# A change to a kernel

A Trainium2 kernel in Tile. Each change is traced through the code before it is run; then its result is given, and at the end why.

## The inputs

From the reference program:

~~~python
kernel_name = 'mk_sandwich_d1_jaxref_r2_48c96b'
~~~

The reference program's inputs, by name, type and shape:

~~~text
L0_attn_r: float32 [8, 2048, 512]
L0_attn_B_re: float32 [64]
L0_attn_B_im: float32 [64]
L0_attn_C_re: float32 [512, 64]
L0_attn_C_im: float32 [512, 64]
L0_attn_P_re: float32 [64]
L0_attn_P_im: float32 [64]
L0_attn_Q_re: float32 [64]
L0_attn_Q_im: float32 [64]
L0_attn_diag_re: float32 [64]
L0_attn_diag_im: float32 [64]
L0_attn_step: float32 [1]
L0_attn_D: float32 [1]
L0_ffn_wf: float32 [512, 512]
L0_ffn_uf: float32 [512, 512]
L0_ffn_bf: float32 [512]
L0_ffn_wi: float32 [512, 512]
L0_ffn_ui: float32 [512, 512]
L0_ffn_bi: float32 [512]
L0_ffn_wc: float32 [512, 512]
L0_ffn_uc: float32 [512, 512]
L0_ffn_bc: float32 [512]
L0_ffn_wo: float32 [512, 512]
L0_ffn_uo: float32 [512, 512]
L0_ffn_bo: float32 [512]
L0_ffn_in_c: float32 [512]
~~~

## The kernel

This version passes the check below. Parts that the changes do not touch are left out, as marked.

~~~python
import math
from contextlib import ExitStack
import numpy as np
import concourse.bass as bass
import concourse.tile as tile
from concourse import mybir
from concourse._compat import with_exitstack
F16 = mybir.dt.float16
F32 = mybir.dt.float32
I32 = mybir.dt.int32
AF = mybir.ActivationFunctionType
ALU = mybir.AluOpType
AX = mybir.AxisListType
PSUM = bass.MemoryType.PSUM
DRAM = bass.MemoryType.DRAM
P = 128
L = 2048
H = 512
NB = 8
NS = 64
NJ = L // P
G = 32
NG = H // G
GB = G * NB
HS = 16
EPS = 1e-5
SC = 32.0
SW = 64.0
LEV = 7
TCKW = dict(schedule_with_timeline_sim=True)
KT = H // P
JF = 4
QC = 4
BP = 2 * P
NQB = NJ // QC
FA11, FA12, FN22, FS1, FS2, FS3, FS4 = range(7)
FB11, FB22, FB21, FT1, FT3, FT2, FT4 = range(7)
UX, UY, UV, UZ = range(4)
FIRST = (((FA11, FB11, UX), (FS2, FT2, UY)), ((FS1, FT1, UV), (FS3, FT3, UZ)))
THEN = ((FA12, FB21, UX), (FN22, FT4, UZ), (FS4, FB22, UV))
ND1 = 3
ND = (2, 2, 3, 3, 3, 3) + (5,) * 10
QRE, QIM, B1, B2, P1, P2, LRE, LIM, STEP, DD = range(10)
@with_exitstack
def s4_gated_block(ctx, tc, a, dbg=None):
    nc = tc.nc
    V, S, T, Q = nc.vector, nc.scalar, nc.tensor, nc.gpsimd
    dma = nc.sync.dma_start
    const = ctx.enter_context(tc.tile_pool(name="const", bufs=1))
    dram = ctx.enter_context(tc.tile_pool(name="dram", bufs=1, space=DRAM))
    kpad = dram.tile([2, H // HS, 2 * P, HS], F16, name="kpad")
    y_d = dram.tile([NJ, P, H // HS, NB, HS], F32, name="y_d")
    x1_d = dram.tile([NJ, P, NB, H], F32, name="x1_d")
    z_d = dram.tile([NJ, P, NB, H], F32, name="z_d")
    u_d = dram.tile([NJ, P, H], F32, name="u_d")
    wf_d = dram.tile([7, P, 2, 7, 2, BP], F16, name="wf_d")
    uo_d = dram.tile([KT, P, 2, H], F16, name="uo_d")
    cst = const.tile([P, 2 * P + 3 * NJ + 2], F32, name="cst")
    dma(out=cst, in_=a["consts"])
# ... lines 60 to 67 left out
    kp = kctx.enter_context(tc.tile_pool(name="kp", bufs=1))
    pcol = kp.tile([P, 10], F32, name="pcol")
    dma(out=pcol, in_=a["pcol"])
    def col(i):
        return pcol[:, i : i + 1]
    at16 = kp.tile([P, 2, P], F16, name="at16")
    bm16 = kp.tile([P, 2, P], F16, name="bm16")
    aps = kp.tile([P, LEV + 1, 2, P], F16, name="aps")
    ch16 = kp.tile([P, 2, H], F16, name="ch16")
    unsc = const.tile([P, 1], F32, name="unsc")
    def split(hi, lo, src):
        S.activation(hi, src, AF.Copy)
        V.tensor_tensor(lo, src, hi, ALU.subtract)
    nhalf = const.tile([P, NB], F32, name="nhalf")
    V.memset(nhalf, -0.5)
    mu1 = kp.tile([P, NJ, NB], F32, name="mu1")
    rs1 = kp.tile([P, NJ, NB], F32, name="rs1")
    cb = kctx.enter_context(tc.tile_pool(name="cb", bufs=2))
    ectx, mctx, rctx, pctx = ExitStack(), ExitStack(), ExitStack(), ExitStack()
    ce = ectx.enter_context(tc.tile_pool(name="ce", bufs=1))
    cm = mctx.enter_context(tc.tile_pool(name="cm", bufs=1))
    cr = rctx.enter_context(tc.tile_pool(name="cr", bufs=2))
    xp = pctx.enter_context(tc.tile_pool(name="xs", bufs=2, side="right"))
    pm_ = kctx.enter_context(tc.tile_pool(name="pm", bufs=2, space=PSUM))
    with ExitStack() as sctx:
        sp = sctx.enter_context(tc.tile_pool(name="setup", bufs=1, side="right"))
        ps = sctx.enter_context(tc.tile_pool(name="setup_ps", bufs=2, space=PSUM))
        lamb = sp.tile([P, 2 * NS], F32, name="lamb")
        dma(out=lamb, in_=a["lamb"])
        prow = sp.tile([2, 3, 2, NS], F32, name="prow")
        dma(out=prow, in_=a["prow"])
        sg2 = sp.tile([2, 2], F32, name="sg2")
        dma(out=sg2, in_=a["sg2"])
        NQ = NJ
        dri = cb.tile([P, 2, NQ, NS], F32, name="dri", tag="m", bufs=4)
        ck = cb.tile([P, 3, H], F32, name="ck", tag="t0", bufs=3)
        craw, cs, kk = ck[:, 0], ck[:, 1], ck[:, 2]
        khz = cb.tile([P, 3, H], F16, name="khz", tag="t0", bufs=3)
# ... lines 106 to 110 left out
        stc = sp.tile([P, 1], F32, name="stc")
        V.tensor_scalar(stc, col(STEP), 1e-6, None, ALU.max)
        hs = sp.tile([P, 1], F32, name="hs")
        V.tensor_scalar(hs, stc, 0.5, None, ALU.mult)
        rhs_ = sp.tile([P, 1], F32, name="rhs_")
# ... lines 116 to 119 left out
        sth = sp.tile([P, NQ], F32, name="sth")
# ... lines 121 to 125 left out
        dss = cb.tile([P, 2, NQ, NS], F32, name="dss", tag="m", bufs=4)
# ... lines 127 to 131 left out
        dcat = cb.tile([P, NQ, 2, NS], F32, name="dcat", tag="m", bufs=4)
        Q.tensor_tensor(dcat[:, :, 0, :], dre, dsq, ALU.mult)
        V.tensor_tensor(dcat[:, :, 1, :], dim, dsq, ALU.mult)
        wc = sp.tile([P, 4], F32, name="wc")
        tw = sp.tile([P, 1], F32, name="tw")
        sb2 = sp.tile([P, 1], F32, name="sb2")
# ... lines 138 to 142 left out
        dT = cb.tile([P, NQ, P], F32, name="dT", tag="m", bufs=4)
        for q in range(0, NQ, 4):
            ptr = ps.tile([P, 4, P], F32, name="ptr")
# ... lines 146 to 148 left out
        pk = ps.tile([P, NQ, 4], F32, name="pk", tag="ptr")
        for q in range(NQ):
            T.matmul(pk[:, q, :], lhsT=dT[:, q, :], rhs=wc, start=True, stop=True)
        def cinv(out, z, n, tag):
            w = z.shape[-1]
            sq = sp.tile([n, 2, w], F32, name="sq" + tag)
            V.tensor_tensor(sq, z, z, ALU.mult)
            den = sp.tile([n, w], F32, name="den" + tag)
            V.tensor_tensor(den, sq[:, 0, :], sq[:, 1, :], ALU.add)
            V.reciprocal(den, den)
            V.tensor_tensor(out[:, 0, :], z[:, 0, :], den, ALU.mult)
            V.scalar_tensor_tensor(out[:, 1, :], z[:, 1, :], -1.0, den, ALU.mult, ALU.mult)
        def cmul(out, x, y, n, tag):
            w = x.shape[-1]
            t1 = sp.tile([n, 2, w], F32, name="t1" + tag, tag=f"t1_{n}_{w}")
            t2 = sp.tile([n, 2, w], F32, name="t2" + tag, tag=f"t2_{n}_{w}")
            V.tensor_tensor(t1, x, y, ALU.mult)
            V.tensor_tensor(out[:, 0, :], t1[:, 0, :], t1[:, 1, :], ALU.subtract)
            V.tensor_tensor(t2[:, 0, :], x[:, 0, :], y[:, 1, :], ALU.mult)
            V.tensor_tensor(t2[:, 1, :], x[:, 1, :], y[:, 0, :], ALU.mult)
            V.tensor_tensor(out[:, 1, :], t2[:, 0, :], t2[:, 1, :], ALU.add)
        kc = sp.tile([P, NQ, 4], F32, name="kc")
        V.tensor_tensor(kc, pk, ccos[:, :, None].to_broadcast([P, NQ, 4]), ALU.mult)
        kd = sp.tile([P, 2, NQ], F32, name="kd")
        V.tensor_scalar(kd[:, 0, :], kc[:, :, 2], 1.0, None, ALU.add)
        V.tensor_copy(kd[:, 1, :], kc[:, :, 3])
        kn = sp.tile([P, 2, NQ], F32, name="kn")
        V.tensor_copy(kn, kc[:, :, 0:2].rearrange("p q c -> p c q"))
        ki = sp.tile([P, 2, NQ], F32, name="ki")
        cinv(ki, kd, P, "h")
        kap = sp.tile([P, 2, NQ], F32, name="kap")
        cmul(kap, kn, ki, P, "i")
        e2i = sp.tile([P, 2, NQ], F32, name="e2i")
        V.tensor_copy(e2i, cst[:, 2 * P : 2 * P + 2 * NJ].rearrange("p (c q) -> p c q", c=2))
        ek = sp.tile([P, 2, NQ], F32, name="ek")
        cmul(ek, kap, e2i, P, "j")
        r8 = sp.tile([P, NQ, 8], F32, name="r8")
# ... lines 186 to 191 left out
        psum_s = ps.tile([8, 2 * NS], F32, name="psum_s", tag="ptr")
        for q in range(NQ):
            T.matmul(psum_s, lhsT=r8[:, q, :], rhs=dcat[:, q].rearrange("p c n -> p (c n)"), start=(q == 0), stop=(q == NQ - 1))
        s8 = sp.tile([8, 2, 2, NS], F32, name="s8")
        V.tensor_copy(s8, psum_s.rearrange("p (c n) -> p c n", c=2)[:, :, None, :].to_broadcast([8, 2, 2, NS]))
        psw = ps.tile([P, P], F32, name="pt")
        for c in range(2):
            T.matmul(psw[:, 0:4], lhsT=s8[:, c].rearrange("p d n -> p (d n)"), rhs=ident[0:8, 4 * c : 4 * c + 4], start=(c == 0), stop=(c == 1))
        cf = sp.tile([P, 4], F32, name="cf")
# ... lines 201 to 204 left out
        wprod = sp.tile([P, 4], F32, name="wprod")
        V.tensor_tensor(wprod, psw[:, 0:4], cf, ALU.mult)
        sq16 = cb.tile([P, 16, P], F32, name="sq16", tag="t0", bufs=3)
        vv = sq16[:, LEV + 1]
        V.tensor_reduce(vv[:, 0:1], wprod, AX.X, ALU.add)
        pq = sp.tile([2, 2, 2, NS], F32, name="pq")
# ... lines 211 to 214 left out
        one_m = sp.tile([2, 2, NS], F32, name="one_m")
        hneg = sp.tile([P, 1], F32, name="hneg")
# ... lines 217 to 219 left out
        dgr = sp.tile([2, 2, NS], F32, name="dgr")
        cinv(dgr, one_m, 2, "a")
        dgp = sp.tile([2, 2, NS], F32, name="dgp")
        cmul(dgp, dgr, pq[:, 0], 2, "b")
        bv = sp.tile([2, 2, NS], F32, name="bv")
        cmul(bv, dgr, pq[:, 1], 2, "c")
        qdp = sp.tile([2, 2, NS], F32, name="qdp")
        cmul(qdp, dgp, pq[:, 1], 2, "d")
        ssum = sp.tile([2, 2, 1], F32, name="ssum")
        V.tensor_reduce(ssum, qdp, AX.X, ALU.add)
        s1 = sp.tile([2, 2, 1], F32, name="s1")
        V.tensor_scalar(s1[:, 0, :], ssum[:, 0, :], hs[0:2], 1.0, ALU.mult, ALU.add)
        V.tensor_scalar(s1[:, 1, :], ssum[:, 1, :], hs[0:2], None, ALU.mult)
        s1i = sp.tile([2, 2, 1], F32, name="s1i")
        cinv(s1i, s1, 2, "e")
        V.tensor_scalar(s1i, s1i, stc[0:2], -1.0, ALU.mult, ALU.mult)
        av = sp.tile([2, 2, NS], F32, name="av")
        tav = sp.tile([2, 2, NS], F32, name="tav")
# ... lines 238 to 242 left out
        omc = sp.tile([P, 2, 1], F32, name="omc")
        V.tensor_scalar(omc[:, 0, :], col(LRE), hneg, 1.0, ALU.mult, ALU.add)
        V.tensor_scalar(omc[:, 1, :], col(LIM), hneg, None, ALU.mult)
        dgc = sp.tile([P, 2, 1], F32, name="dgc")
        cinv(dgc, omc, P, "f")
        lc = sp.tile([P, 2, 1], F32, name="lc")
        V.tensor_scalar(lc[:, 0, :], col(LRE), stc, None, ALU.mult)
        V.tensor_scalar(lc[:, 1, :], col(LIM), stc, None, ALU.mult)
        dge = sp.tile([P, 2, 1], F32, name="dge")
        cmul(dge, dgc, lc, P, "g")
        ndge = sp.tile([P, 1], F32, name="ndge")
        V.tensor_scalar(ndge, dge[:, 1, :], -1.0, None, ALU.mult)
        def et(name):
            return sp.tile([P, P], F32, name=name, bufs=2)
        e, etr, atr = et("e"), et("etr"), sq16[:, 0]
        atrs = [atr]
        pe = ps.tile([P, P], F32, name="pe")
        T.matmul(pe, lhsT=av.rearrange("p c n -> p (c n)"), rhs=bv.rearrange("p c n -> p (c n)"), start=True, stop=True)
        pt = ps.tile([P, P], F32, name="pt")
# ... lines 262 to 267 left out
        def keep_a(lv, e):
            af = et("af")
            Q.tensor_tensor(af, e, ident, ALU.add)
            split(aps[:, lv, 0, :], aps[:, lv, 1, :], af)
        def double_v(lv, atr):
            n = 1 << lv
            pv = ps.tile([P, P], F32, name="pe")
            T.matmul(pv[:, 0:n], lhsT=atr, rhs=vv[:, 0:n], start=True, stop=True)
            V.tensor_copy(vv[:, n : 2 * n], pv[:, 0:n])
        keep_a(0, e)
        for lv in range(1, LEV + 1):
            pe = ps.tile([P, P], F32, name="pe")
            T.matmul(pe, lhsT=atr, rhs=e, start=True, stop=True)
            pt = ps.tile([P, P], F32, name="pt")
# ... lines 282 to 291 left out
        mx = sp.tile([P, 2], F32, name="mx")
# ... lines 293 to 296 left out
        mxx = sp.tile([P, 1], F32, name="mxx")
        V.tensor_tensor(mxx, mx[:, 0:1], mx[:, 1:2], ALU.max)
        V.tensor_scalar(mxx, mxx, 1e-30, None, ALU.max)
        pm = ps.tile([P, P], F32, name="pt")
        T.transpose(pm[0:1, :], mxx, ident)
        mrow = sp.tile([1, P], F32, name="mrow")
        V.tensor_reduce(mrow[:, 0:1], pm[0:1, :], AX.X, ALU.max)
        orow = sp.tile([1, P], F32, name="orow")
        V.memset(orow, 1.0)
        pm2 = ps.tile([P, P], F32, name="pe")
        T.matmul(pm2[:, 0:1], lhsT=orow, rhs=mrow[:, 0:1], start=True, stop=True)
        mall = sp.tile([P, 1], F32, name="mall")
        V.tensor_copy(mall, pm2[:, 0:1])
        V.tensor_scalar(mall.bitcast(I32), mall.bitcast(I32), 0x7F800000, None, ALU.bitwise_and)
        svi = sp.tile([P, 1], I32, name="svi")
# ... lines 312 to 316 left out
        pb = ps.tile([P, P], F32, name="pt")
# ... lines 318 to 321 left out
        pkk = ps.tile([P, H], F32, name="ptr")
        T.matmul(pkk, lhsT=vs, rhs=cs, start=True, stop=True)
        V.tensor_copy(kk, pkk)
        dsc = sp.tile([P, 1], F32, name="dsc")
# ... lines 326 to 330 left out
    WORDER = (0, 1, 2, 4, 5, 6, 3)
    wjob = {}
    def weight_pieces(w, i):
        sc = SW if w in (0, 1, 2, 3) else SW / 2
        def halves(dst, src, scale):
            S.activation(dst[0], src, AF.Copy, scale=scale)
            V.scalar_tensor_tensor(dst[1], src, scale, dst[0], ALU.mult, ALU.subtract)
        def load():
            wl = wjob[w, i] = FJ.tile([P, 2, H], F32, name="wl")
            dma(out=wl, in_=a["wt"][w].rearrange("(a k) p m -> p k a m", a=2)[:, i])
        def sums(part):
            wl = wjob[w, i]
            a11, a21, a12 = wl[:, 0, 0:BP], wl[:, 0, BP:], wl[:, 1, 0:BP]
            if part == 0:
                ws = wjob["s", w, i] = FJ.tile([P, 4, BP], F32, name="ws")
                V.tensor_tensor(ws[:, 0], a21, wl[:, 1, BP:], ALU.add)
                V.tensor_tensor(ws[:, 2], a11, a21, ALU.subtract)
            else:
                ws = wjob["s", w, i]
                V.tensor_tensor(ws[:, 1], ws[:, 0], a11, ALU.subtract)
                V.tensor_tensor(ws[:, 3], a12, ws[:, 1], ALU.subtract)
        def plain():
            wl = wjob.pop((w, i))
            wr = FJ.tile([P, 3, 2, BP], F16, name="wr")
            halves((wr[:, 0:2, 0], wr[:, 0:2, 1]), wl[:, :, 0:BP], sc)
            halves((wr[:, 2, 0], wr[:, 2, 1]), wl[:, 1, BP:], -sc)
            dma(out=wf_d[WORDER.index(w), :, i, 0:3], in_=wr)
        def summed():
            ws = wjob.pop(("s", w, i))
            wq = FJ.tile([P, 4, 2, BP], F16, name="wq")
            halves((wq[:, :, 0], wq[:, :, 1]), ws, sc)
            dma(out=wf_d[WORDER.index(w), :, i, 3:7], in_=wq)
        return load, lambda: sums(0), lambda: sums(1), plain, summed
    def out_pieces(i):
        def load():
            wl = wjob[7, i] = FJ.tile([P, 2, H], F32, name="wl")
            dma(out=wl, in_=a["wt"][7, 2 * i : 2 * i + 2].rearrange("k p m -> p k m"))
        def split_():
            wl = wjob.pop((7, i))
            wq = FJ.tile([P, 2, 2, H], F16, name="wq")
            S.activation(wq[:, :, 0], wl, AF.Copy, scale=SW / 2)
            V.scalar_tensor_tensor(wq[:, :, 1], wl, SW / 2, wq[:, :, 0], ALU.mult, ALU.subtract)
            dma(out=uo_d[2 * i : 2 * i + 2].rearrange("k p a m -> p k a m"), in_=wq)
        return load, lambda: None, lambda: None, lambda: None, split_
    def first_piece(gt, m):
        un = FJ.tile([P, H], F32, name="un")
        dma(out=un, in_=a["un"][gt, m])
        V.scalar_tensor_tensor(un, un, 1.0, c0r, ALU.mult, ALU.mult, accum_out=puc[:, gt, m : m + 1])
    def mm3(out, w, x, start=True, stop=True):
        T.matmul(out, lhsT=w(0), rhs=x(0), start=start, stop=False)
        T.matmul(out, lhsT=w(1), rhs=x(0), start=False, stop=False)
        T.matmul(out, lhsT=w(0), rhs=x(1), start=False, stop=stop)
    def lnstat(src, tag):
        n = len(src)
        st = FE.tile([P, n, 6], F32, name="st" + tag)
        mv = FE.tile([P, n, 2], F32, name="mv" + tag, bufs=2)
        rs = FE.tile([P, n], F32, name="rs" + tag, bufs=2)
        for i, v in enumerate(src):
            V.bn_stats(st[:, i], v)
        for i in range(n):
            V.bn_aggr(mv[:, i], st[:, i])
        V.tensor_scalar(rs, mv[:, :, 1], EPS, None, ALU.add)
        return n, mv, rs, tag
    def lnscale(s_, neg=True):
        n, mv, rs, tag = s_
        Q.tensor_tensor(rs, rs, nhalf[:, 0:n], ALU.pow)
        mu = mv[:, :, 0]
        if neg:
            mu = FE.tile([P, n], F32, name="nm" + tag, bufs=2)
            Q.tensor_tensor(mu, mv[:, :, 0], rs, ALU.mult)
            Q.tensor_scalar(mu, mu, -1.0, None, ALU.mult)
        return [(mu[:, i : i + 1], rs[:, i : i + 1]) for i in range(n)]
    xfs = {}
    def forms(q, t, i, xa, pt):
# ... lines 405 to 407 left out
        if i == 0:
            xfs[q, t] = (FT if t % 2 else FE).tile([P, 7, 2, 2, BP], F16, name="xf")
        xf, cs = xfs[q, t], slice(i * P, (i + 1) * P)
        b1 = FJ.tile([P, 2, 2, P], F32, name="b1", tag="un")
        ts = FJ.tile([P, 4, 2, P], F32, name="ts", tag="ws")
# ... lines 413 to 420 left out
    SE = H // HS - 4
    def early_tiles():
        ya = early["y"] = [cb.tile([P, 2, H // HS, 2, HS], F32, name="ya", tag="m", bufs=4) for _ in range(2)]
        xa = cb.tile([P, 2, 2, H], F32, name="xra", tag="t0", bufs=3)
        xb = FJ.tile([P, 2, H], F32, name="xr", tag="wl"), FE.tile([P, 2, H], F32, name="xrb", tag="y")
        for cj in range(QC):
            early[cj] = ya[cj % 2][:, cj // 2], xb[cj // 2] if cj % 2 else xa[:, cj // 2]
        for cj in (0, 2, 1, 3):
            dma(out=early[cj][1], in_=a["r"][0:2, cj * P : (cj + 1) * P].rearrange("t p h -> p t h"))
            dma(out=early[cj][0][:, 0:SE], in_=y_d[cj, :, 0:SE, 0:2])
    def early_y(sl, y):
        v = y.rearrange("p (c b) h -> p c b h", b=NB)
        for i in range(2):
            Q.tensor_copy(early["y"][i][:, :, sl], v[:, i:QC:2, 0:2])
    def early_row(t, parts=(0, 1)):
        st = early.setdefault(("st", t), {})
        def stat(cj):
# ... lines 438 to 440 left out
            else:
                sa = st.pop((cj, "a"))
                mv = FE.tile([P, 1, 2], F32, name="mvy", bufs=2)
                rs = FE.tile([P, 1], F32, name="rsy", bufs=2)
# ... lines 445 to 449 left out
        def sum_(cj):
            y, xr = early[cj]
            m, rs = st[cj]
            if t:
                S.activation(y[:, :, t], y[:, :, t], AF.Identity, scale=rs, bias=m)
            else:
                V.tensor_scalar(y[:, :, t], y[:, :, t], m, rs, ALU.subtract, ALU.mult)
            xv = xr[:, t].rearrange("p (g h) -> p g h", h=HS)
            Q.tensor_tensor(xv, y[:, :, t], xv, ALU.add)
        def xstat(cj):
            st[cj] = lnscale(lnstat([early[cj][1][:, t]], "x"), False)[0]
        def xnorm(cj):
            if cj == 1:
                normed["o"] = FJ.tile([P, 2, H], F32, name="xa1", tag="wq")
            x = normed[cj] = normed["o"][:, cj // 2] if cj % 2 else FE.tile([P, H], F32, name="xa", bufs=2)
            V.tensor_scalar(x, early[cj][1][:, t], *st[cj], ALU.subtract, ALU.mult)
# ... lines 466 to 470 left out
        if 0 in parts and not t:
            for cj in (0, 2, 1, 3):
                sa = st[cj, "a"] = FE.tile([P, 2, 6], F32, name="sa", bufs=4)
# ... lines 474 to 477 left out
    JQ = 8
    JP = 2
    MAN = {mybir.EngineType.PE, mybir.EngineType.Activation, mybir.EngineType.DVE, mybir.EngineType.Pool}
    with ExitStack() as cctx:
        px = cctx.enter_context(tc.tile_pool(name="px", bufs=3, space=PSUM, reuse_waits="tile"))
        py = cctx.enter_context(tc.tile_pool(name="py", bufs=3, space=PSUM, reuse_waits="tile"))
        us, xs_, ms, t0s, xgs, pxs, pys, ys = ({} for _ in range(8))
        def stats(j):
            HB, nd = NB // 2, ND[j]
            mv = xp.tile([P, NB, 2], F32, name="mv")
            sm = xp.tile([P, 3, NB], F32, name="sm")
            ve = xp.tile([P, NB], F32, name="ve")
            st = xp.tile([P, NB, 6], F32, name="st")
            xh = []
            for i in range(2):
                tag = ("y", "xg", "y", "xg", "u2")[(2 * j + i) % 5]
                xh.append((cr if tag == "xg" else ce if tag == "u2" else cb).tile([P, HB, H], F32, name="xs", tag=tag, bufs=1 if tag == "u2" else 2))
# ... lines 495 to 500 left out
            for b in range(na):
                jk = xp.tile([P, H], F16, name="jk", bufs=1)
                S.activation(jk, row(nd + b), AF.Copy, accum_out=sm[:, 0, b : b + 1])
            S.mul(sm[:, 1, 0:na], sm[:, 0, 0:na], -1.0 / H)
            for b in range(na):
                jk = xp.tile([P, H], F16, name="jk", bufs=1)
# ... lines 507 to 512 left out
            xc = xp.tile([P, 2 * G, NB], F32, name="xc")
            for i in range(2):
                bs = slice(i * HB, (i + 1) * HB)
                Q.tensor_tensor(xc[:, :, bs].rearrange("p h b -> p b h"), xh[i][:, :, 0 : 2 * G], mu1[:, j, bs, None].to_broadcast([P, HB, 2 * G]), ALU.subtract)
            V.tensor_tensor(xc, xc, rs1[:, j, None, :].to_broadcast([P, 2 * G, NB]), ALU.mult)
            for g in range(2):
                xv = xc[:, g * G : (g + 1) * G]
                S.activation(us[g][:, j, 0], xv, AF.Copy)
                Q.tensor_tensor(us[g][:, j, 1], xv, us[g][:, j, 0], ALU.subtract)
        def load_x(g):
            us[g] = (cb, cr, ce)[g % 3].tile([P, NJ, 2, G, NB], F16, name="u", tag=f"u{g % 3}", bufs=1)
            for jq in range(NJ // JQ):
                xg = cr.tile([P, JQ, G, NB], F32, name="xg")
                dma(out=xg, in_=a["xr"][jq * JQ : (jq + 1) * JQ, :, g].rearrange("j p h b -> p j h b"))
                xgs[g, jq] = xg
        def norm_x(g, jp, part):
            if g not in us or not 0 <= jp < NJ // JP:
                return
            j0 = jp * JP
            js = slice(j0, j0 + JP)
            u, xg = us[g], xgs[g, j0 // JQ][:, j0 % JQ : j0 % JQ + JP]
            bc = lambda m: m[:, js, None, :].to_broadcast([P, JP, G, NB])
            if part == 0:
                Q.tensor_tensor(xg, xg, bc(mu1), ALU.subtract)
            elif part == 1:
                V.tensor_tensor(xg, xg, bc(rs1), ALU.mult)
            elif part == 2:
                S.activation(u[:, js, 0], xg, AF.Copy)
            else:
                (V if g == 2 else Q).tensor_tensor(u[:, js, 1], xg, u[:, js, 0], ALU.subtract)
        def chain_in(g, j):
            if j == 0:
                xs_[g] = (ce, cb)[g % 2].tile([P, NJ - 1, 2, GB], F16, name="x", bufs=1)
            u = us[g].rearrange("p j i h b -> p j i (h b)")
            pxs[g, j] = px.tile([P, GB], F32, name="pxt")
            mm3(pxs[g, j], lambda i: bm16[:, i, :], lambda i: u[:, j, i, :], stop=(j == 0))
        def chain_hi(g, j):
            if j:
                for i in range(2):
                    T.matmul(pxs[g, j], lhsT=at16[:, i, :], rhs=xs_[g][:, j - 1, 0, :], start=False, stop=False)
        def chain_lo(g, j):
            x, pxt = xs_[g], pxs.pop((g, j))
            if j:
                T.matmul(pxt, lhsT=at16[:, 0, :], rhs=x[:, j - 1, 1, :], start=False, stop=True)
            split(x[:, j, 0, :], x[:, j, 1, :], pxt)
        def chain_step(g, j):
            chain_hi(g, j)
            chain_lo(g, j)
        def load_taps(g):
            for sl in (2 * g, 2 * g + 1):
                t0 = cb.tile([P, 2, P, HS], F16, name="t0", bufs=3)
                base = kpad[:, sl, 1 : P + 1, :]
                tap = bass.AP(base.tensor, base.offset, [[HS, P], [2 * P * H, 2], [1, P * HS]])
                dma(out=t0.rearrange("p i t h -> p i (t h)"), in_=tap)
                t0s[sl] = t0
                m = cb.tile([P, 2, P, HS], F16, name="m", bufs=4)
                Q.tensor_copy(m[:, :, 0:4, :], mb[:, :, :, sl * HS : (sl + 1) * HS])
                ms[sl] = m
        def tap_step(sl, lv, k):
            m, n = ms[sl], 1 << lv
            kw = min(n, 512 // HS)
            pmt = pm_.tile([P, 512], F32, name="pmt")
            pv = pmt[:, 0 : kw * HS]
            mm3(pv, lambda i: aps[:, lv, i, :], lambda i: m[:, i, k : k + kw, :].rearrange("p k h -> p (k h)"))
            split(m[:, 0, n + k : n + k + kw, :].rearrange("p k h -> p (k h)"),
                  m[:, 1, n + k : n + k + kw, :].rearrange("p k h -> p (k h)"), pv)
        def tap_steps(g):
            steps = [(lv, k) for lv in range(2, LEV) for k in range(0, 1 << lv, min(1 << lv, 512 // HS))]
            return [(sl, lv, k) for lv, k in steps for sl in (2 * g, 2 * g + 1)]
        def conv_mm(g, hg):
            u, x = us[g], xs_[g]
            if hg % 4 == 0:
                pys[g] = py.tile([P, 4, NJ * NB], F32, name="pyt")
            sl, hm = 2 * g + hg // HS, hg % HS
            t0, m = t0s[sl], ms[sl]
            o = pys[g][:, hg % 4, :]
            mm3(o, lambda i: t0[:, i, :, hm], lambda i: u[:, :, i, hg, :], stop=False)
            mm3(o[:, NB:], lambda i: m[:, i, :, hm], lambda i: x[:, :, i, hg * NB : (hg + 1) * NB], start=False)
        def conv_out(g, c4):
            h4 = c4 * 4 % HS
            sl = (g * G + c4 * 4) // HS
            if h4 == 0:
                ys[sl] = cb.tile([P, NJ * NB, HS], F32, name="y")
            y = ys[sl]
            S.activation(y[:, :, h4 : h4 + 4], pys[g].rearrange("p h c -> p c h"), AF.Gelu, scale=unsc)
            if h4 == HS - 4:
                dma(out=y_d[:, :, sl].rearrange("j p b h -> p j (b h)"), in_=y.rearrange("p (j b) h -> p j (b h)", b=NB))
        def weights(w):
            i = WORDER.index(w)
            wts[w] = (FW if i < 2 else FV if i == 2 else FT).tile([P, 2, 7, 2, BP], F16, name=f"w{w}", bufs=1)
            d = dma(out=wts[w], in_=wf_d[i])
        def conv_last(g):
            u, x = us[g], xs_[g]
            yt = {}
            for j0, j1, hn in ((0, JF, HS), (JF, NJ, 4)):
                n = j1 - j0
                for sl in (2 * g, 2 * g + 1):
                    t0, m = t0s[sl], ms[sl]
                    if j0 == 0:
                        yt[sl] = cb.tile([P, NJ * NB, HS], F32, name="y")
                    y = yt[sl][:, j0 * NB : j1 * NB]
                    for h0 in range(0, HS, hn):
                        pyt = py.tile([P, hn, n * NB], F32, name="pyt")
                        for hm in range(h0, h0 + hn):
                            hg = sl % 2 * HS + hm
                            o, c = pyt[:, hm - h0], NB if j0 == 0 else 0
                            mm3(o, lambda i: t0[:, i, :, hm], lambda i: u[:, j0:j1, i, hg, :], stop=False)
                            mm3(o[:, c:], lambda i: m[:, i, :, hm],
                                lambda i: x[:, max(j0 - 1, 0) : j1 - 1, i, hg * NB : (hg + 1) * NB], start=False)
                        S.activation(y[:, :, h0 : h0 + hn], pyt.rearrange("p h c -> p c h"), AF.Gelu, scale=unsc)
                    if j0 == 0:
                        early_y(sl, yt[sl])
                    dma(out=y_d[j0:j1, :, sl].rearrange("j p b h -> p j (b h)"), in_=y.rearrange("p (j b) h -> p j (b h)", b=NB))
                if j0 == 0:
                    early_row(0, (1,))
            for i in range(2):
                pt = [pm_.tile([P, KT, P], F32, name="pmt") for _ in range(2)]
                forms(0, 0, i, [normed[i], normed[i + 2]], pt)
            early_row(1)
            for cj in range(QC):
                dma(out=x1_d[cj, :, 0:2], in_=early[cj][1])
        mb = cm.tile([P, 2, 4, H], F16, name="mb")
        for k in range(4):
            pmt = pm_.tile([P, 512], F32, name="pmt")
            lv, src = ((0, None), (0, 0), (1, 0), (1, 1))[k]
            mm3(pmt, lambda i: aps[:, lv, i, :], lambda i: ch16[:, i, :] if src is None else mb[:, i, src, :])
            split(mb[:, 0, k, :], mb[:, 1, k, :], pmt)
        for g in range(2):
            us[g] = (cb, cr, ce)[g % 3].tile([P, NJ, 2, G, NB], F16, name="u", tag=f"u{g % 3}", bufs=1)
# ... lines 642 to 652 left out
        jobs = [weight_pieces(w, i) for w in WORDER for i in range(2)] + [out_pieces(i) for i in range(2)]
        firsts = [(gt, m) for gt in range(3) for m in range(KT)]
        JS = (2, 5, 8, 12)
        work = {}
        def at(g, s_, f):
            work.setdefault((g, s_), []).append(f)
        for n, job in enumerate(jobs):
            if n < NG - 3:
                at(n + 1, 0 if n == 0 else -1, job[0])
# ... lines 662 to 665 left out
            else:
                s0 = 5 * (n - NG + 3)
                for k, f in enumerate(job):
                    at(NG - 2, s0 + k, f)
        for n, (gt, m) in enumerate(firsts):
            at(n + 1, 14, lambda gt=gt, m=m: first_piece(gt, m))
        wts = {}
        for g in range(NG):
            nxt, nn = g + 1 < NG, g < NG - 2
            ahead = g > 0 and nxt
            if g == 1:
                FJ = ctx.enter_context(tc.tile_pool(name="fj", bufs=1, side="right", reuse_waits="tile"))
                c0r = FJ.tile([P, H], F32, name="c0r")
                dma(out=c0r, in_=a["c0r"])
                puc = FJ.tile([P, 3, KT], F32, name="puc")
            if g == NG - 2:
                rctx.close()
                FW = ctx.enter_context(tc.tile_pool(name="fw", bufs=1, side="right", reuse_waits="tile"))
                for w in range(2):
                    weights(w)
            if not nxt:
                ectx.close()
                FV = ctx.enter_context(tc.tile_pool(name="fv", bufs=1, side="right", reuse_waits="tile"))
                FE = ctx.enter_context(tc.tile_pool(name="fe", bufs=1, side="right", reuse_waits="tile"))
                fcol = FE.tile([P, 4, KT], F32, name="fcol")
            with tc.manual_schedule(engines=MAN if nxt else MAN | {mybir.EngineType.SP}):
# ... lines 692 to 699 left out
                if not nxt:
                    early_tiles()
                    for sl in (2 * g - 2, 2 * g - 1):
                        early_y(sl, ys[sl])
                    dma(out=fcol, in_=a["fcol"])
                    weights(2)
# ... lines 706 to 709 left out
                for s_ in range(NJ):
                    if s_ % 2 == 0 and s_:
                        conv_out(g, s_ // 2 - 1)
                    if nn:
                        d = ND1 if g == 1 else 0
                        while norms and s_ >= d and (s_ == NJ - 1 or len(norms) > 4 + 2 * NJ * (NJ - 1 - s_) // (NJ - d)):
                            norm_x(g + 2, *norms.pop(0))
                    conv_mm(g, 2 * s_)
                    if ahead and s_ < NJ - 1:
                        chain_hi(g + 1, s_)
                    conv_mm(g, 2 * s_ + 1)
                    if ahead and s_ < NJ - 1:
                        chain_lo(g + 1, s_)
                    if ahead and 1 <= s_ <= 12:
                        tap_step(*taps[s_ - 1])
                    if ahead and s_ < NJ - 2:
                        chain_in(g + 1, s_ + 1)
                    for f in work.get((g, s_), ()):
# ... lines 728 to 730 left out
    FT = ctx.enter_context(tc.tile_pool(name="ft", bufs=1, reuse_waits="tile"))
    pu = ctx.enter_context(tc.tile_pool(name="pu", bufs=3, space=PSUM, reuse_waits="tile"))
    pq_ = ctx.enter_context(tc.tile_pool(name="pq", bufs=1, space=PSUM, reuse_waits="tile"))
    xrs, xas, cds, units, gates, us_, cfs, heads = {}, {}, {}, {}, {}, {}, {}, {}
    def prep(q, tp, cj):
        c, s_ = QC * q + cj, {}
        def load():
            s_["y"] = FE.tile([P, H // HS, 2, HS], F32, name="y")
            dma(out=s_["y"], in_=y_d[c, :, :, 2 * tp : 2 * tp + 2])
            s_["x"] = FJ.tile([P, 2, H], F32, name="xr", tag="wl")
            dma(out=s_["x"], in_=a["r"][2 * tp : 2 * tp + 2, c * P : (c + 1) * P].rearrange("t p h -> p t h"))
        def stat():
            s_["s"] = lnstat([s_["y"][:, :, t] for t in range(2)], "y")
        def scale():
            s_["s"] = lnscale(s_["s"])
        def sum_():
            y, xr = s_["y"], s_["x"]
            for t, (nm, rs) in enumerate(s_["s"]):
                yv, xv = y[:, :, t], xr[:, t].rearrange("p (g h) -> p g h", h=HS)
                S.activation(yv, yv, AF.Identity, scale=rs, bias=nm)
                Q.tensor_tensor(xv, yv, xv, ALU.add)
        def store():
            dma(out=x1_d[c, :, 2 * tp : 2 * tp + 2], in_=s_["x"])
        return load, stat, scale, sum_, store
    def turn(q, t, i):
        xa, s_ = [], []
        def load():
            for h in range(2):
                x = FE.tile([P, H], F32, name="xa", bufs=2)
                dma(out=x, in_=x1_d[QC * q + i + 2 * h, :, t])
                xa.append(x)
        def stat():
            s_.append(lnstat(xa, "x"))
        def scale():
            s_.extend(lnscale(s_.pop()))
        def norm():
            for x, (nm, rs) in zip(xa, s_):
                S.activation(x, x, AF.Identity, scale=rs, bias=nm)
        def split_():
            pt = pq_.tile([P, 2, KT, P], F32, name="pt")
            forms(q, t, i, xa, [pt[:, h] for h in range(2)])
        return load, stat, scale, norm, split_
    def mms(u, prods, w, x, opens, stop):
        seen = set()
        n = [(f, b, d, k, i) for f, b, d in prods for k in range(2) for i in range(3)]
        for j, (f, b, d, k, i) in enumerate(n):
            bank = d // 2
            T.matmul(u[:, d], lhsT=w(f, b, i == 1, k), rhs=x(f, b, i == 2, k), start=opens and bank not in seen,
                     stop=stop and j == len(n) - 1, skip_group_check=True)
            seen.add(bank)
    def views(key):
        q, t, kind, n = key
        xf = xfs[q, t]
        if kind == "z":
            cs = slice(n * P, (n + 1) * P)
            return (lambda f, b, l, k: xf[:, b, int(l), k, cs], lambda f, b, l, k: wts[3][:, k, f, int(l)]), None
        ms = slice(n * P, (n + 1) * P)
        w, uw, cf = wts[kind], wts.get(4 + kind), cfs.get((q, t - 1))
        return ((lambda f, b, l, k: w[:, k, f, int(l), ms], lambda f, b, l, k: xf[:, b, int(l), k]),
                (lambda f, b, l, k: uw[:, k, f, int(l), ms], lambda f, b, l, k: cf[k][:, b, int(l)]))
    def places(key, prods):
        return [(f, b, {UV: UZ, UZ: UV}.get(d, d) if key[2] == "z" else d) for f, b, d in prods]
    def part_a(key):
        q, t, kind, n = key
        z = kind == "z"
        u = units[key] = pu.tile([P, 4, BP], F32, name="u")
        for pr in FIRST:
            mms(u, places(key, pr), *views(key)[0], True, not t or z)
        if t and not z:
            mms(u, FIRST[0][:1] + FIRST[1] + FIRST[0][1:], *views(key)[1], False, True)
        if z:
            if n == 0:
                gates["z"] = FJ.tile([P, 2, BP], F32, name="zc", tag="un")
            c22 = gates["z"][:, n]
        else:
            g = gates[key] = FJ.tile([P, 4, BP], F32, name="gate2", tag="wq") if kind == 2 else FT.tile([P, 4, BP], F32, name=f"gate{kind}")
            c22 = g[:, 2]
        z_, v_ = (UV, UZ) if z else (UZ, UV)
        u2 = u2p[:, len(u2s) % 2]
        u2s.append(key)
        S.activation(u2, u[:, UX], AF.Copy)
        V.tensor_tensor(u2, u2, u[:, UY], ALU.add)
        V.tensor_tensor(c22, u2, u[:, z_], ALU.add)
        V.tensor_tensor(c22, c22, u[:, v_], ALU.add)
        V.tensor_tensor(u[:, 2:4], u[:, 2:4], u2[:, None].to_broadcast([P, 2, BP]), ALU.add)
    def part_b(key):
        q, t, kind, n = key
        u, z = units.pop(key), kind == "z"
        wx, wc = views(key)
        mms(u, places(key, THEN), *wx, False, z or not t)
        if z:
            zt, zc = FT.tile([P, 3, BP], F32, name="zt"), gates["z"]
            S.activation(zt[:, 0], u[:, UX], AF.Copy)
            S.activation(zt[:, 1:3], u[:, 2:4], AF.Copy)
            def store():
                o = z_d[QC * q + n, :, t], z_d[QC * q + n + 2, :, t]
                dma(out=o[0], in_=zt[:, 0:2].rearrange("p a b -> p (a b)"))
                dma(out=o[1][:, 0:BP], in_=zt[:, 2])
                dma(out=o[1][:, BP:], in_=zc[:, n])
            return store
        if t:
            mms(u, THEN, *wc, False, True)
        g = gates[key]
        bs = (bias if t else bias0)[:, kind]
        act = lambda o, s_, b: S.activation(o, s_, AF.Tanh, scale=gsc[kind], bias=b)
        act(g[:, 2], g[:, 2], bs[:, n + 2 : n + 3])
        act(g[:, 0:2], u[:, 0:3:2], bs[:, n : n + 1])
# ... lines 838 to 842 left out
    def state(q, t, n):
        f, ig = gates.pop((q, t, 0, n)), gates.pop((q, t, 2, n))
        if t == 0:
            cds[q, n] = FT.tile([P, 4, BP], F32, name=f"cd{n}")
        cd = cds[q, n]
        for h in range(2):
            hs = slice(2 * h, 2 * h + 2)
            if t == 0:
                V.tensor_scalar(f[:, hs], f[:, hs], 1.0, c0d[:, n + 2 * h : n + 2 * h + 1], ALU.add, ALU.mult)
# ... lines 852 to 858 left out
        cf = FT.tile([P, 7, 2, BP], F16, name=f"cf{n}", bufs=2 - n)
        cfs.setdefault((q, t), []).append(cf)
        parts = ((0, cd[:, 0]), (slice(3, 5), ts[:, 0:2]), (slice(5, 7), ts[:, 2:4]), (slice(1, 3), cd[:, 2:4]))
        for fs, src in parts:
            S.activation(cf[:, fs, 0], src, AF.Copy)
        for fs, src in parts:
            V.tensor_tensor(cf[:, fs, 1], src, cf[:, fs, 0], ALU.subtract)
    def last(q):
        end, uws, uo = q == NQB - 1, [], []
        def load():
            bo = FT.tile([P, H], F32, name="bo", tag="x1r", bufs=2)
            dma(out=bo, in_=a["bo"])
            if end:
                u4 = FE.tile([P, KT, 2, H], F16, name="uw", tag="xf")
                dma(out=u4, in_=uo_d.rearrange("k p a m -> p k a m"))
                uws.extend(u4[:, k] for k in range(KT))
            else:
                for k in range(KT):
                    uw = FT.tile([P, 2, H], F16, name="uw", tag="zr", bufs=4)
                    dma(out=uw, in_=uo_d[k])
                    uws.append(uw)
            uws.append(bo)
        def sums():
            cf = cfs[q, NB - 1]
            uu = [pu.tile([P, 4, BP], F32, name="u").rearrange("p (a b) c -> p a (b c)", a=2) for _ in range(2)]
            for cj in range(QC):
                i, cs = cj // 2, slice(cj % 2 * P, (cj % 2 + 1) * P)
                ps = [(k, b) for k in range(KT) for b in (((FB11,) if i == 0 else (FB11, FT1)) if k < 2 else ((FB21,) if i == 0 else (FB22,)))]
                for n, (k, b) in enumerate(ps):
                    mm3(uu[i][:, cj % 2], lambda l: cf[k % 2][:, b, l, cs], lambda l: uws[k][:, l],
                        start=(n == 0), stop=(n == len(ps) - 1))
            for cj in range(QC):
                p_ = uu[cj // 2][:, cj % 2]
                if end:
                    us_[QC * q + cj] = u_ = p_
                else:
                    u_ = FT.tile([P, H], F32, name="u_", tag="zr", bufs=4)
                    uo.append(u_)
                V.scalar_tensor_tensor(u_, uws[KT], SW, p_, ALU.mult, ALU.add)
        def store():
            for cj in range(QC):
                dma(out=u_d[QC * q + cj], in_=uo[cj])
        return (load, sums) if end else (load, sums, store)
    def head(q, cj, t):
        c, s_ = QC * q + cj, {}
        def load():
            if c not in us_:
                us_[c] = FJ.tile([P, H], F32, name="ur", tag="wr")
                dma(out=us_[c], in_=u_d[c])
            s_["z"] = FT.tile([P, H], F32, name="zr", bufs=4)
            dma(out=s_["z"], in_=z_d[c, :, t])
        def sum_():
            Q.tensor_tensor(s_["z"], s_["z"], us_[c], ALU.add)
        def gate():
            S.activation(s_["z"], s_["z"], AF.Tanh, scale=1.0 / SW)
        def stat():
            s_["s"] = lnstat([s_["z"]], "h")
        def scale():
            s_["s"] = lnscale(s_["s"])[0]
        def load_x():
            s_["x"] = FT.tile([P, H], F32, name="x1r", bufs=2)
            dma(out=s_["x"], in_=x1_d[c, :, t])
        def out():
            nm, rs = s_["s"]
            S.activation(s_["z"], s_["z"], AF.Identity, scale=rs, bias=nm)
            Q.tensor_tensor(s_["x"], s_["x"], s_["z"], ALU.add)
        def store():
            dma(out=a["out"][c, :, t], in_=s_["x"])
        return load, sum_, gate, stat, scale, load_x, out, store
    def tail(q, cj, tp, n):
        c, s_ = QC * q + cj, {}
        def load():
            w = (0, 1, 2, 3, 5, 6)[n // 3]
            if n % 3 == 0:
                tails[w] = (FW if w < 2 else FV if w == 2 else FT).tile([P, 3, 2, H], F32, name="zz", tag=f"w{w}", bufs=1)
            s_["z"] = tails[w][:, n % 3]
            dma(out=s_["z"], in_=z_d[c, :, 2 * tp : 2 * tp + 2])
        def load_x():
            s_["x"] = (FT, FT, FJ, FJ, FJ, FE)[n % 6].tile([P, 2, H], F32, name="xx", tag=("gate0", "gate1", "wq", "wl", "ws", "y")[n % 6])
            dma(out=s_["x"], in_=x1_d[c, :, 2 * tp : 2 * tp + 2])
        def sum_():
            for i in range(2):
                z = s_["z"][:, i]
                V.tensor_tensor(z, z, us_[c], ALU.add)
                S.activation(z, z, AF.Tanh, scale=1.0 / SW)
        def stat():
            s_["s"] = lnscale(lnstat([s_["z"][:, i] for i in range(2)], "h"))
        def norm():
            for i, (nm, rs) in enumerate(s_["s"]):
                S.activation(s_["z"][:, i], s_["z"][:, i], AF.Identity, scale=rs, bias=nm)
        def out():
            for i in range(2):
                z, x = s_["z"][:, i], s_["x"][:, i]
                (V if n % 4 == 3 and i else Q).tensor_tensor(x, x, z, ALU.add)
        def store():
            dma(out=a["out"][c, :, 2 * tp : 2 * tp + 2], in_=s_["x"])
        return load, load_x, sum_, stat, norm, out, store
    tails = {}
    gsc = (0.5 / SW, 0.5 / SW, 1.0 / SW)
    bias = FE.tile([P, 3, KT], F32, name="bias")
    bias0 = FE.tile([P, 3, KT], F32, name="bias0")
    c0d = FE.tile([P, KT], F32, name="c0d")
# ... lines 961 to 965 left out
    u2p, u2s = FJ.tile([P, 2, BP], F32, name="u2p", tag="c0r"), []
    todo = {}
    def put(fs, base, ps):
        for f, p in zip(fs, ps):
            todo.setdefault(base + p, []).append(f)
    def go(p):
        for f in todo.pop(p, ()):
            f()
    steps = [(q, t) for q in range(NQB) for t in range(NB)]
    pairs = [(q, tp) for q in range(NQB) for tp in range(NB // 2)]
    chunks = [(g, cj) for g in range(1, len(pairs)) for cj in (0, 2, 1, 3)]
    PA, PB = (5, 7, 8, 10, 11), (12, 16, 17, 19, 20)
    when = [(0, (0, 2, 3, 4, 5)), (0, (5, 7, 8, 9, 10)), (0, (11, 13, 14, 15, 16)),
            (1, (1, 3, 4, 5, 6)), (1, (7, 9, 10, 11, 12)), (1, (13, 16, 17, 19, 20))]
    when += [(n, p) for n in range(2, len(steps)) for p in (PA, PB)]
    for n, (q, t) in enumerate(steps):
        b = 16 * n
        for (gp, cj), (n_, p) in zip(chunks, when):
            if n_ == n:
                put(prep(*pairs[gp], cj), b, p)
        if n + 1 < len(steps):
            for i in range(2):
                put(turn(*steps[n + 1], i), b, (((2, 5, 6, 7, 8), (9, 10, 11, 12, 13)) if n else ((0, 1, 2, 3, 4), (5, 6, 8, 9, 11)))[i])
        if q and t:
            for i in range(5 if t < 5 else 4):
                r = 5 * t - 5 + i - max(t - 5, 0)
                put(head(q - 1, r // NB, r % NB), b, [1 + 3 * i + d for d in (0, 2, 4, 6, 8, 9, 10, 12)])
        if q and t == 0:
            put(last(q - 1), b, (5, 7, 8))
    put([lambda w=w: weights(w) for w in (3, 5, 6, 4)], 0, (1, 4, 7, 10))
    with tc.manual_schedule(engines=MAN | {mybir.EngineType.SP}):
        before = None
        for n, (q, t) in enumerate(steps):
            zs = [(q, t, "z", i) for i in range(2)]
            gs = [(q, t, gt, mp) for mp in range(2) for gt in (1, 2, 0)]
            def finish(key, p):
                st_ = part_b(key)
                if st_:
                    put([st_], p, [1 if n else 0])
            for sl, key in enumerate(zs + gs if n else gs + zs):
                p = 16 * n + 2 * sl
                part_a(key)
                go(p)
                late = n and sl == 2
                if sl == 3 and n:
                    finish(zs[1], p + 1)
                    before = gs[0]
                if before and not late:
                    finish(before, p + 1)
                if not late:
                    before = key
                go(p + 1)
                if n == 0 and sl == 7:
                    finish(before, p + 2)
                    before = None
        part_b(before)
        for p in sorted(todo):
            go(p)
        for f in last(NQB - 1):
            f()
        rows = [tail(NQB - 1, cj, tp, 4 * cj + tp) for cj in range(QC) for tp in range(NB // 2)]
        for n in range(len(rows) + 5):
            for st_, d in ((0, 0), (6, 5), (2, 1), (1, 2), (3, 2), (4, 3), (5, 3)):
                if 0 <= n - d < len(rows):
                    rows[n - d][st_]()
_CONSTS = {}
def _constants():
    if not _CONSTS:
# ... lines 1034 to 1043 left out
        _CONSTS["sg2"] = np.array([[1.0, 0.0], [-1.0, 0.0]], np.float32)
    return _CONSTS
def _arrays(d):
    g = lambda n: np.asarray(d[n], dtype=np.float32)
    a = dict(_constants())
    dup = lambda v: np.concatenate([v, v])
    pair = lambda u, v: np.concatenate([u, v])
    qr, qi = g("L0_attn_Q_re"), g("L0_attn_Q_im")
    br, bi = g("L0_attn_B_re"), g("L0_attn_B_im")
# ... lines 1053 to 1063 left out
    a["rr"] = g("L0_attn_r").reshape(NB, NJ, P, H)[:, :, ::-1].transpose(1, 2, 0, 3)
    w = np.stack([g("L0_ffn_" + n) for n in ("wf", "wi", "wc", "wo", "uf", "ui", "uc", "uo")])
    a["wt"] = w.transpose(0, 2, 1).reshape(8, KT, P, H)
    a["fcol"] = np.stack([g("L0_ffn_" + n).reshape(KT, P) for n in ("bf", "bi", "bc", "in_c")]).transpose(2, 0, 1)
    a["un"] = np.stack([g("L0_ffn_" + n) for n in ("uf", "ui", "uc")]).reshape(3, KT, P, H)
    a["c0r"] = np.broadcast_to(g("L0_ffn_in_c"), (P, H))
    a["bo"] = np.broadcast_to(g("L0_ffn_bo"), (P, H))
    a["r"] = g("L0_attn_r")
    return {k: np.ascontiguousarray(v) for k, v in a.items()}
def kernel(**inputs):
    import concourse.bacc as bacc
    from concourse.bass_utils import run_bass_kernel_spmd
    nc = bacc.Bacc("TRN2", target_bir_lowering=False, num_devices=1)
    arrays = {f"in_{k}": v for k, v in _arrays(inputs).items()}
    a = {k[3:]: nc.dram_tensor(k, v.shape, mybir.dt.from_np(v.dtype), kind="ExternalInput").ap() for k, v in arrays.items()}
    a["out"] = nc.dram_tensor("out", (NJ, P, NB, H), F32, kind="ExternalOutput").ap()
    with tile.TileContext(nc, **TCKW) as tc:
        s4_gated_block(tc, a)
    r = run_bass_kernel_spmd(nc, [arrays], core_ids=[0])
    return np.ascontiguousarray(r.results[0]["out"].transpose(2, 0, 1, 3)).reshape(NB, L, H)
~~~

## The check

Each version is built for the chip and then run in the instruction-level simulator with its race detector on. The run must end, and the outputs must be finite and agree with the reference within bounds. A version can fail by a data race, a semaphore race, a deadlock, NaN or inf, wrong values, a read of memory that it has not written, or a refusal by the build. The simulator fills memory that was never written with NaN and refuses most reads of bytes that still belong to an earlier tile. Tile gives a tile its slot at its first write; tiles of one tag take their slots in the order in which the code first writes them, while other ready work may be reordered; a deadlock over slots is found when the kernel is built.

## Change 1, to the kernel above

~~~diff
--- before.py
+++ after.py
@@ -864,41 +864,49 @@
         for fs, src in parts:
             V.tensor_tensor(cf[:, fs, 1], src, cf[:, fs, 0], ALU.subtract)
     def last(q):
-        end, uws, uo = q == NQB - 1, [], []
+        end, uws, uo, us = q == NQB - 1, [], [], {}
         def load():
-            bo = FT.tile([P, H], F32, name="bo", tag="x1r", bufs=2)
-            dma(out=bo, in_=a["bo"])
             if end:
                 u4 = FE.tile([P, KT, 2, H], F16, name="uw", tag="xf")
                 dma(out=u4, in_=uo_d.rearrange("k p a m -> p k a m"))
                 uws.extend(u4[:, k] for k in range(KT))
+                return
+            for i, (pool, tag) in enumerate(((FJ, "wl"), (FE, "y"))):
+                u2 = pool.tile([P, 2, 2, H], F16, name="uw", tag=tag)
+                dma(out=u2, in_=uo_d[2 * i : 2 * i + 2].rearrange("k p a m -> p k a m"))
+                uws.extend(u2[:, k] for k in range(2))
+        def load_b():
+            bo = FT.tile([P, H], F32, name="bo", tag="x1r", bufs=2)
+            dma(out=bo, in_=a["bo"])
+            uws.append(bo)
+        def sums(cj):
+            cf, i, cs = cfs[q, NB - 1], cj // 2, slice(cj % 2 * P, (cj % 2 + 1) * P)
+            if end and cj % 2:
+                u = us[cj - 1]
             else:
-                for k in range(KT):
-                    uw = FT.tile([P, 2, H], F16, name="uw", tag="zr", bufs=4)
-                    dma(out=uw, in_=uo_d[k])
-                    uws.append(uw)
-            uws.append(bo)
-        def sums():
-            cf = cfs[q, NB - 1]
-            uu = [pu.tile([P, 4, BP], F32, name="u").rearrange("p (a b) c -> p a (b c)", a=2) for _ in range(2)]
-            for cj in range(QC):
-                i, cs = cj // 2, slice(cj % 2 * P, (cj % 2 + 1) * P)
-                ps = [(k, b) for k in range(KT) for b in (((FB11,) if i == 0 else (FB11, FT1)) if k < 2 else ((FB21,) if i == 0 else (FB22,)))]
-                for n, (k, b) in enumerate(ps):
-                    mm3(uu[i][:, cj % 2], lambda l: cf[k % 2][:, b, l, cs], lambda l: uws[k][:, l],
-                        start=(n == 0), stop=(n == len(ps) - 1))
-            for cj in range(QC):
-                p_ = uu[cj // 2][:, cj % 2]
-                if end:
-                    us_[QC * q + cj] = u_ = p_
-                else:
-                    u_ = FT.tile([P, H], F32, name="u_", tag="zr", bufs=4)
-                    uo.append(u_)
-                V.scalar_tensor_tensor(u_, uws[KT], SW, p_, ALU.mult, ALU.add)
+                u = pu.tile([P, 4, BP], F32, name="u").rearrange("p (a b) c -> p a (b c)", a=2)
+            us[cj] = u
+            ps = [(k, b) for k in range(KT) for b in (((FB11,) if i == 0 else (FB11, FT1)) if k < 2 else ((FB21,) if i == 0 else (FB22,)))]
+            for n, (k, b) in enumerate(ps):
+                mm3(u[:, cj % 2], lambda l: cf[k % 2][:, b, l, cs], lambda l: uws[k][:, l],
+                    start=(n == 0), stop=(n == len(ps) - 1))
+        def out(cj):
+            p_ = us[cj][:, cj % 2]
+            if end:
+                V.scalar_tensor_tensor(p_, uws[KT], SW, p_, ALU.mult, ALU.add)
+                us_[QC * q + cj] = p_
+            else:
+                u_ = FT.tile([P, H], F32, name="u_", tag="zr", bufs=4)
+                S.activation(u_, p_, AF.Copy)
+                if cj == 0:
+                    S.mul(uws[KT], uws[KT], SW)
+                Q.tensor_tensor(u_, u_, uws[KT], ALU.add)
+                uo.append(u_)
         def store():
             for cj in range(QC):
                 dma(out=u_d[QC * q + cj], in_=uo[cj])
-        return (load, sums) if end else (load, sums, store)
+        one = lambda f, cj: lambda: f(cj)
+        return [load, load_b] + [one(f, cj) for cj in range(QC) for f in (sums, out)] + ([] if end else [store])
     def head(q, cj, t):
         c, s_ = QC * q + cj, {}
         def load():
@@ -975,23 +983,28 @@
     pairs = [(q, tp) for q in range(NQB) for tp in range(NB // 2)]
     chunks = [(g, cj) for g in range(1, len(pairs)) for cj in (0, 2, 1, 3)]
     PA, PB = (5, 7, 8, 10, 11), (12, 16, 17, 19, 20)
-    when = [(0, (0, 2, 3, 4, 5)), (0, (5, 7, 8, 9, 10)), (0, (11, 13, 14, 15, 16)),
-            (1, (1, 3, 4, 5, 6)), (1, (7, 9, 10, 11, 12)), (1, (13, 16, 17, 19, 20))]
-    when += [(n, p) for n in range(2, len(steps)) for p in (PA, PB)]
+    P3 = (1, 3, 4, 5, 6), (7, 9, 10, 11, 12), (13, 16, 17, 19, 20)
+    when = [(0, p) for p in ((0, 2, 3, 4, 5), (5, 7, 8, 9, 10), (11, 13, 14, 15, 16))] + [(1, p) for p in P3]
+    for n, (q, t) in enumerate(steps):
+        if n > 1 and t:
+            when += [(n, p) for p in (P3 if t in (2, 4) else P3[:2] if t == NB - 1 else (PA, PB))]
     for n, (q, t) in enumerate(steps):
         b = 16 * n
         for (gp, cj), (n_, p) in zip(chunks, when):
             if n_ == n:
                 put(prep(*pairs[gp], cj), b, p)
+        if q and t == 0:
+            put(last(q - 1), b, (-2, 4, 3, 5, 5, 7, 7, 9, 13, 14, 15))
         if n + 1 < len(steps):
+            ps = ((2, 5, 6, 7, 8), (9, 10, 11, 12, 13))
+            if t == 0:
+                ps = ((0, 1, 2, 3, 5), (6, 7, 8, 9, 10)) if n else ((0, 1, 2, 3, 4), (5, 6, 8, 9, 11))
             for i in range(2):
-                put(turn(*steps[n + 1], i), b, (((2, 5, 6, 7, 8), (9, 10, 11, 12, 13)) if n else ((0, 1, 2, 3, 4), (5, 6, 8, 9, 11)))[i])
+                put(turn(*steps[n + 1], i), b, ps[i])
         if q and t:
             for i in range(5 if t < 5 else 4):
                 r = 5 * t - 5 + i - max(t - 5, 0)
                 put(head(q - 1, r // NB, r % NB), b, [1 + 3 * i + d for d in (0, 2, 4, 6, 8, 9, 10, 12)])
-        if q and t == 0:
-            put(last(q - 1), b, (5, 7, 8))
     put([lambda w=w: weights(w) for w in (3, 5, 6, 4)], 0, (1, 4, 7, 10))
     with tc.manual_schedule(engines=MAN | {mybir.EngineType.SP}):
         before = None
@@ -1006,8 +1019,8 @@
                 p = 16 * n + 2 * sl
                 part_a(key)
                 go(p)
-                late = n and sl == 2
-                if sl == 3 and n:
+                late = n and t and sl == 2
+                if sl == 3 and n and t:
                     finish(zs[1], p + 1)
                     before = gs[0]
                 if before and not late:
~~~

### Trace

1. The diff in order.
   - `last`, load: weights go into two tiles `[P,2,2,H]` F16 on tags `wl` (FJ) and `y` (FE) instead of four on `zr`; the end case keeps `u4`.
   - `load_b`: `bo` on `x1r` becomes its own piece.
   - `sums(cj)`: one `pu` tile per chunk, or per pair at the end.
   - `out(cj)`: ScalarE copy from PSUM, `S.mul` of `bo` once, Pool add in SBUF; the end case stays on VectorE in PSUM.
   - The returned list has 2 + 8 + 1 = 11 pieces, or 10 at the end.
   - `when`: new slots for `prep`; steps with t = 0 after n = 1 get none, and t = 2 and 4 get `P3`.
   - `last(q-1)` is put at -2, 4, 3, 5, 5, 7, 7, 9, 13, 14, 15. `turn` has new positions for t = 0.
   - `late` now needs t nonzero.

2. Pieces against positions for q >= 1, t = 0: load -2, load_b 4, sums0 3, out0 5, sums1 5, out1 7, sums2 7, out2 9, sums3 13, out3 14, store 15. Does sums0 at 3 use `bo` before it exists? It reads `uws[k]` for k = 0..3, appended by load at -2. `uws[KT]` is first read by out0 at 5, and load_b appended it at 4. At 5, out0 was put before sums1. The names close.

3. Is `cfs[q-1, NB-1]` complete at position 3? The last gate of the previous step is finished in `finish(before, p + 1)` at sl = 0, before `go(p + 1)` = position 1. The call to `state` sits among left-out lines of `part_b`, and the old code read the same list at 7. `cf1` has one buffer; its next writer would follow gs[5], finished at sl = 0 of the next step, past sums3 at 13. `cf0` has two buffers, and the (q,0) one takes the slot of (q-1,6). No clash is visible.

4. PSUM: `pu` has 3 tiles of 4*256*4 = 4096 B, 2 banks each, 6 banks; `pq` has 2*4*128*4 = 4096 B, 2 banks. Total 8, unchanged. Live `pu` tiles at t = 0:
   - Position 3: z1, sums0 = 2. sl = 2 opens gs0: 3. z1 finishes (late is false), out0 frees one, sums1 opens: gs0, sums1.
   - sl = 3 opens gs1: 3; gs0 finishes, out1 frees, sums2 opens: gs1, sums2.
   - sl = 4 opens gs2: 3; gs1 finishes, out2 frees.
   - Position 13: gs4, sums3; sl = 7 opens gs5: 3; out3 frees at 14 before gs4 finishes.
   Three is never exceeded. At t >= 1, the late path holds z1, gs0, gs1 = 3. This is where dropping `late` at t = 0 is needed, and it is done.

5. Operands of `out`. ScalarE reads fp32 PSUM and writes SBUF; Pool reads only `u_` and `bo`, both SBUF. The Trainium skill's PSUM page bars Pool from PSUM, and neither operand is there. `S.mul` runs once at cj = 0 before the first Pool add; the value is p + SW*bo, as before. The accumulation flags: each `u[:, cj % 2]` is 2 KiB, one bank, with its own start, so no group shares a bank. Correct.

6. Slots of `zr` (4) and `x1r` (2). The last head of a t = 7 step is put at 10 + d: its `out` is at 20, position 4 of the next step, and its `load_x` at 19, position 3. `u_` is first needed at 5. For `x1r`, head i = 2 stores at 19, position 3, so `bo` at 4 has a slot beside head i = 3. The four `u_` are stored at 15, and the next head loads at 17. These close.

7. Tags `wl` and `y`, one buffer each: 2*2*512*2 = 4096 B fits the 4096 B of `xr` and `y`. The weights hold them from -2 to sums3 at 13. Does a `prep` overlap? t = 7 takes `P3[:2]`, whose last store is at 12, and the load is at 14 of that step. t = 0 has no `prep`; t = 1 starts with PA at 5, after sums3. That side closes.

8. Then the joins between `prep` chunks themselves. Each `prep` does, on tags `y` and `wl`: load, stat, scale, sum_, store. `dma = nc.sync.dma_start`, so load and store both sit on SP. Lists: `P3` third = (13,16,17,19,20), PA starts at 5, PB = (12,16,17,19,20).
   - Step 0 to 1: store at 16, next load at 16 + 1 = 17. In order.
   - Step 1 to 2: n = 1 uses all of `P3`, third store at 16 + 20 = 36. Step 2 is t = 2, and `P3 if t in (2, 4)` gives its first load at 32 + 1 = 33. Earlier it was PA: 32 + 5 = 37, after 36.
   So the load of the next chunk is now traced three positions before the store of the previous one.

9. Can a second slot absorb this? `FJ` is `bufs=1` and `s_["x"] = FJ.tile([P, 2, H], F32, name="xr", tag="wl")` gives no `bufs`; `FE` is `bufs=1` and `y` gives none either. One slot each. The `zip` with `chunks` does use these entries: the first three serve n = 0, the next three n = 1, and the seventh is (2, (1,3,4,5,6)); 60 chunks exist.

10. Follow the SP queue at n = 2. `tc.manual_schedule(engines=MAN | {mybir.EngineType.SP})` keeps SP in the written order. Position 33: `dma(out=s_["y"], ...)` needs the old `y` freed, whose last readers are ScalarE and Pool in `sum_` at 16 + 19 = 35. Then `dma(out=s_["x"], in_=a["r"]...)` needs the old `xr` freed. Its last reader is `dma(out=x1_d[...], in_=s_["x"])` at 36, on the same SP queue, behind the load. The load waits for a store that cannot issue before the load: a cycle independent of timing.

11. Does it recur? t = 3 uses PB, store at +20 = position 4 of t = 4, whose `P3` loads at 1. Likewise t = 1 with PB before t = 2 for q >= 1. From t = 2 to 3: store at position 4, PA at 5, in order. So the fault is at every entry to t = 2 and t = 4 while chunks remain.

12. Remaining: `turn` at t = 0, n > 0: (0,1,2,3,5) and (6,7,8,9,10), splits in order, and the previous second turn ends at 13. The tail end case loads `bo` after `u4`, with `us[cj-1]` kept for odd cj; two `pu` tiles in all. Nothing further appears.

13. The new `last` holds together in names, banks and slots. The rewritten `when` does not: the one-slot `wl` tag is asked for again at 33 while its old holder is released only by an SP instruction at 36. The cycle is certain on every schedule and lies in slot allocation, so it should be found at build as a deadlock before any value is computed.

Verdict before the run: it deadlocks (chance of passing: 4 in 100).

### Result

The version deadlocked.

~~~text
DeadlockException: Deadlock detected!
Tile xr_10872 (needed by I-10873, InstDMACopy from kernel.py::741) is waiting for a slot of tag 'wl' of pool 'fj' (bufs=1); all of that tag's slots are held by xr_10653.
Tile zt_11094 (needed by I-11095, InstActivation from kernel.py::823) is waiting for a slot of tag 'zt' (without tag= or offset=, a tile's tag is its name) of pool 'ft' (bufs=1); all of that tag's slots are held by zt_10926.
Tile u_11142 (needed by I-11143, InstMatmult from kernel.py::778) is waiting for a slot of tag 'u' (without tag= or offset=, a tile's tag is its name) of pool 'pu' (bufs=3); all of that tag's slots are held by u_10874, u_10941, u_11016.
If the tiles on a line above must be live at the same time, raise bufs= for their tag or give some of them another tag.
  line 1093, in kernel: with tile.TileContext(nc, **TCKW) as tc:
~~~

## Trying a fix

Step 10 found it: `xr_10872`, loaded by line 741, waits for `wl` of `fj`, `bufs=1`, held by `xr_10653`; the `zt` and `u` lines follow. The same slip lies at t = 7: `P3[:2]` loads at 1, PB stores at 4. Three late-starting slots are needed, freeing `wl` by 14.

~~~diff
--- before.py
+++ after.py
@@ -985,8 +985,9 @@
     PA, PB = (5, 7, 8, 10, 11), (12, 16, 17, 19, 20)
     P3 = (1, 3, 4, 5, 6), (7, 9, 10, 11, 12), (13, 16, 17, 19, 20)
+    L3 = (4, 6, 7, 8, 9), (9, 11, 12, 13, 14), (15, 17, 18, 19, 20)
     when = [(0, p) for p in ((0, 2, 3, 4, 5), (5, 7, 8, 9, 10), (11, 13, 14, 15, 16))] + [(1, p) for p in P3]
     for n, (q, t) in enumerate(steps):
         if n > 1 and t:
-            when += [(n, p) for p in (P3 if t in (2, 4) else P3[:2] if t == NB - 1 else (PA, PB))]
+            when += [(n, p) for p in (L3 if t in (2, 4) else L3[:2] if t == NB - 1 else (PA, PB))]
     for n, (q, t) in enumerate(steps):
         b = 16 * n
~~~

Every store now precedes the next load: at 4, 9 and 14 both share a position, but the store was put first. The last store at 14 precedes the `uw` loads. Chunk counts stay, so 20, 36 and 52 are ready for the turns of steps 9, 17 and 25. The main risk is the hidden rest of the change: `forms` at 5 for t = 0 takes tag `un` before the `zc` store at 6, and its reads are partly left out. Chance of passing: 82 in 100.

The patched version passed the check.

The run confirms the ordering of `L3`; the patched version was not run on a chip. The patch cures the fault and keeps the rewritten `last`. It gives up the load at 1 for t = 2, 4 and 7. No run tested t = 7 alone, so that part is not proven by itself. "freeing `wl` by 14" holds for `L3[:2]`; the third entry stores at 20. The worry about `un` and `zc` did not come true.

## Why change 1 failed

A load that waits for a one-buffer slot has to stand behind the store that releases it when both are on one queue kept in written order. The rule follows from `bufs=1`, `dma = nc.sync.dma_start` and the `tc.manual_schedule` line that includes SP. Before the change, `PA` at 5 came after every store at position 4 of a step.

On a chip. The build stops while the instructions are being ordered, so no program exists and nothing reaches a chip.

The trace in hindsight. The forecast of a deadlock was right. Steps 8 to 10 hold and decided it: 33 against 36, one `wl` slot, one ordered SP queue. Step 11 is incomplete: `PB` at t = 6 also stores at position 4 of t = 7, where `P3[:2]` loads at 1. Step 3 rested on left-out lines of `part_b`. The absence of tag `y` from the message fits step 10, where the last readers of `y` are on other engines. The patched version passes with the rewritten `last` unchanged, which settles the doubts of steps 2 to 7 for this check.

To carry over. When a hand-written schedule moves the loads of a one-slot tile, compare each load position with the previous store position across every step boundary, because a load placed ahead of its releasing store on the same ordered queue closes a cycle.
